# A change to a kernel

A Trainium2 kernel in raw Bass. Each change is traced through the code before it is run; then its result is given, and at the end why.

## The inputs

From the reference program:

~~~python
kernel_name = 'mk_metaformer_d2_conv_nhwc512_r4_d81c88'
~~~

The reference program's inputs, by name, type and shape:

~~~text
x: float32 [4, 32, 32, 128]
L0_conv_qkv_w: float32 [384, 128]
L0_conv_qkv_b: float32 [384]
L0_conv_proj_w: float32 [128, 128]
L0_conv_proj_b: float32 [128]
L0_ffn_router_w: float32 [128, 8]
L0_ffn_w1: float32 [8, 128, 256]
L0_ffn_w2: float32 [8, 256, 128]
L0_ffn_w3: float32 [8, 128, 256]
L1_conv_gamma: float32 [1, 1, 1, 128]
L1_conv_beta: float32 [1, 1, 1, 128]
L1_ffn_router_w: float32 [128, 8]
L1_ffn_router_b: float32 [8]
L1_ffn_w1: float32 [8, 128, 256]
L1_ffn_b1: float32 [8, 256]
L1_ffn_wg: float32 [8, 256, 256]
L1_ffn_bg: float32 [8, 256]
L1_ffn_wv: float32 [8, 256, 256]
L1_ffn_bv: float32 [8, 256]
L1_ffn_w2: float32 [8, 256, 128]
L1_ffn_b2: float32 [8, 128]
~~~

## The kernel

This version passes the check below. Parts that the changes do not touch are left out, as marked.

~~~python
import numpy as np
import concourse.bass as bass
from concourse import mybir
from contextlib import ExitStack
F32 = mybir.dt.float32
F32R = mybir.dt.float32r
BF16 = mybir.dt.bfloat16
I32, U32, U16 = mybir.dt.int32, mybir.dt.uint32, mybir.dt.uint16
ALU = mybir.AluOpType
ACT = mybir.ActivationFunctionType
AXIS_X = mybir.AxisListType.X
P = 128
TOKENS = 4 * 32 * 32
TILES = TOKENS // P
BLOCK = 512
BLOCKS = TOKENS // BLOCK
BT = BLOCK // P
WIN = 64
BW = BLOCK // WIN
HEADS, HD = 16, 8
HP = HEADS // 2
E, FF = 8, 256
FT = FF // P
UNITS = E * FT
GROUPS, MEMBERS = 4, 32
ATT_EPS, TOK_EPS, WHITEN_EPS = 1e-6, 1e-5, 1e-7
NEWTON_STEPS = 3
# ... lines 28 to 34 left out
    place = np.where(d[:, None] < half, n[None, :] // 8, n[None, :] % 8)
# ... lines 36 to 52 left out
def half_constants():
    one = np.uint16(0x3F80)
    return np.concatenate([np.eye(P), np.triu(np.ones((P, P)), 1), np.ones((P, P))], 1).astype(np.uint16) * one
REGION = TOKENS + P
REGION_ROWS = E * REGION + P
PAIRS = 2 * TOKENS
ROW, GATE_AT, PLACE_AT = 130, 128, 129
OUT_OF_RANGE = 1 << 20
FILL = 16
FILLS = -(-REGION_ROWS // (P * FILL))
UNIT = 8
MOE_GROUPS = (8, 16, 16, 31)
GROUP_AT = tuple(sum(MOE_GROUPS[:g]) for g in range(len(MOE_GROUPS)))
GROUP_MAX = max(MOE_GROUPS)
TILES_MOE = sum(MOE_GROUPS)
REGS = 8
RING = 16
YRING = 4
FLIGHTS = 8
CONST_AT, CONST_WIDTH = {}, 0
for _name, _table in constants().items():
    CONST_AT[_name] = (CONST_WIDTH, _table.shape[1])
    CONST_WIDTH += _table.shape[1]
SMALL_AT, SMALL_WIDTH = {}, 0
for _name, _width in (("qk_bias", 4), ("v_bias", P), ("proj_bias", P), ("router0", E), ("router1", E),
                      ("router1_bias", E), ("gamma", P), ("beta", P), ("b1", UNITS)):
    SMALL_AT[_name] = (SMALL_WIDTH, _width)
    SMALL_WIDTH += _width
PIECES = BLOCKS * BT
BLOCK_STEP = {"a_stats": -7, "a_y": -6, "T": -5, "Q": -4, "K": -3, "Q0": -3, "Kb0": -2, "Q1": -1, "Kb1": -1,
              "V0": 0, "Vm0": 1, "V1": 2, "Vm1": 3, "J": 7, "J_add": 7, "stats1": 7, "rows": 8, "turn": 9}
UNIT_STEP = {"logits": 10, "route": 11, "gates": 11, "place": 12, "list": 13}
PIECE_STEP = {"S": -1, "max": 0, "sub": 0, "exp": 0, "sum": 1, "norm": 1, "PT": 2, "O": 3}
PUT_STEP = 12
SPLIT_STEP = tuple(3 * e - 6 for e in range(E))
TILE0 = PIECES + 1
FOLD_AT, FOLD_GAP = TILE0 + 22, 5
RAW_AT = 31
WARM_PIECE, WARM_BLOCK, WARM_CHAIN = 8, 6, 3
COV_STEP = {"sum0": 0, "c_stats": 0, "yc": 1, "yturn": 2, "mean": 2, "cov": 3}
HEAD1 = {0: 0, 1: 1, 2: 2, 3: 3, 4: 8, 5: 10, 6: 16, 7: 18}
ROUTE1 = (3, 5, 16, 24)
PUT1 = {0: tuple([4] * 8), 1: tuple([6] * 8), 2: tuple(19 + j for j in range(8)), 3: tuple(27 + 2 * j for j in range(8))}
TILE1 = 8
ORDER = ("up", "Vm0", "Vm1", "J", "O", "S", "V0", "V1", "dn", "out", "xt", "ht", "T",
         "a_y", "Kb0", "Kb1", "rows", "route", "white", "max", "J_add", "sub", "sum", "Q", "K", "exp", "Q0", "Q1", "norm",
         "a_stats", "yc", "sum0", "stats1", "turn", "logits", "gates", "place", "list", "put",
         "PT", "split", "fold_w", "fold", "c_stats", "yturn", "mean", "cov")
def tile_steps(layer, at):
    for t in range(TILES_MOE):
        T = layer * TILES_MOE + t
        if t % 2 == 0:
            yield at[t] - 1, "xt", layer * PAIRS_MOE + t // 2
        yield at[t], "up", T
        yield at[t] + 1, "ht", T
        yield at[t] + 2, "dn", T
        yield at[t] + 2, "out", T
def first_layer():
    for n in range(BLOCKS):
        for name, s in BLOCK_STEP.items():
            yield BT * n + s, name, n
    for p in range(PIECES):
        for name, s in PIECE_STEP.items():
            yield p + s, name, p
    for u in range(len(MOE_GROUPS)):
        last = BT * (2 * u + 1)
        for name, s in UNIT_STEP.items():
            yield last + s, name, 2 * u + 1 if name == "logits" else u
        for j in range(UNIT):
            yield last + PUT_STEP + j, "put", u * UNIT + j
    for e in range(E):
        yield SPLIT_STEP[e], "split", e
        yield FOLD_AT + FOLD_GAP * e - 2, "fold_w", e
        yield FOLD_AT + FOLD_GAP * e, "fold", e
    yield from tile_steps(0, [TILE0 + t for t in range(TILES_MOE)])
def between():
    for i in range(BLOCKS):
        for name, s in COV_STEP.items():
            yield i + s, name, i
def second_layer():
    for i in range(BLOCKS):
        b, s, gap = BLOCKS + i, HEAD1[i], 1 if i >= 4 else 0
        yield s, "white", i
        yield s + gap + 0.1, "stats1", b
        yield s + 2 * gap + 0.2, "rows", b
        yield s + 1 + 3 * gap, "turn", b
        if b % 2:
            yield s + 1 + 4 * gap, "logits", b
    for u in range(len(MOE_GROUPS)):
        U, s = len(MOE_GROUPS) + u, ROUTE1[u]
        yield s, "route", U
        yield s, "gates", U
        yield s + (u > 0), "place", U
        yield s + (u > 0), "list", U
        for j in range(UNIT):
            yield PUT1[u][j], "put", U * UNIT + j
    yield from tile_steps(1, [TILE1 + t for t in range(TILES_MOE)])
def in_order(steps):
    return [(name, i) for _, _, i, name in sorted((s, ORDER.index(name), i, name) for s, name, i in steps)]
PAIRS_MOE = (TILES_MOE + 1) // 2
LAYER0, MIDDLE, LAYER1 = in_order(first_layer()), in_order(between()), in_order(second_layer())
PAIR_BANKS, COV_BANKS = (0, 4, 6), (4, 5, 6, 7)
UP_BANKS, WHITE_BANKS = (0, 7), (6, 4)
BANK = {"T": 3, "V0": 3, "V1": 3, "turn": 3, "O": 2, "J": 3, "logits": 2, "place": 2, "xt": 1, "ht": 5, "dn": 4, "fold": 6}
TURNS = {"S": PAIR_BANKS, "PT": PAIR_BANKS, "Q": PAIR_BANKS, "K": PAIR_BANKS, "up": UP_BANKS, "white": WHITE_BANKS,
         "yturn": COV_BANKS, "mean": COV_BANKS, "cov": COV_BANKS}
SIDE, NEWTON0, NEWTON1 = 3, 6, 7
def bank_fills():
    table, needs, filled, turn, pair_end, single_end = {}, {}, [0] * 8, {}, [0] * 8, [0] * 8
    for name, i in LAYER0 + MIDDLE + LAYER1:
        if name in TURNS:
            banks = TURNS[name]
            b = banks[turn.get(banks, 0) % len(banks)]
            turn[banks] = turn.get(banks, 0) + 1
        elif name in BANK:
            b = BANK[name]
        else:
            continue
        needs[name, i] = [(b, filled[b])] if filled[b] else []
        table[name, i] = (b, filled[b])
        filled[b] += 1
        if TURNS.get(name) is PAIR_BANKS:
            pair_end[b + 1] = filled[b]
            if single_end[b + 1]:
                needs[name, i].append((b + 1, single_end[b + 1]))
                single_end[b + 1] = 0
        elif b % 2:
            single_end[b] = filled[b]
            if pair_end[b]:
                needs[name, i].append((b - 1, pair_end[b]))
                pair_end[b] = 0
    return table, needs
FILL_OF, NEEDS = bank_fills()
def build(nc, x, const, halves, small, att_w, proj_w, w13, w2_0, w1gv, w2_1, gv_bias, b2, place, out):
    ctx = ExitStack()
    with ctx:
        def sb(name, shape, dt=F32):
            return ctx.enter_context(nc.sbuf_tensor(name, shape, dt))
        def sem(name):
            return ctx.enter_context(nc.semaphore(name))
        def after(engine, semaphore, count):
            if count > 0:
                engine.wait_ge(semaphore, count)
        X = sb("X", [P, TILES, P])
        C = sb("C", [P, CONST_WIDTH])
        S = sb("S", [P, SMALL_WIDTH])
        qkv_w = sb("qkv_w", [P, 5, P])
        wo = sb("wo", [P, P])
# ... lines 201 to 219 left out
        RAW = FT * (P + 2 * FF)
        spare = sb("spare", [P, UNIT * 2 * ROW])
# ... lines 222 to 253 left out
        with ExitStack() as attention:
            def asb(name, shape):
                return attention.enter_context(nc.sbuf_tensor(name, shape, F32))
            ya = asb("ya", [P, BT, P])
            yaT = [work[:, k, :] for k in (4, 5)]
            Q = asb("Q", [P, BLOCK])
            Kbd = asb("Kbd", [P, BW, 4, WIN])
            On = asb("On", [P, BLOCK])
            Sx = asb("Sx", [P, 3, HEADS * WIN])
            tq, tk = asb("tq", [P, 2, BLOCK]), asb("tk", [P, 2, BLOCK])
            kr = tk[:, 0, :]
            PT = asb("PT", [P, HP, P])
            Vm = asb("Vm", [P, BW, 4, HP * HD])
        fetched = sb("fetched", [P, 4, BT, 2 * P])
        rows_b = sb("rows_b", [P, UNIT, 2, ROW])
        yc = sb("yc", [P, 2, BT, P])
        matrices = sb("matrices", [P, 8, P])
        mean_c, cov, covd, sig, N1, tmpn = (matrices[:, k, :] for k in range(6))
        Pm = matrices[:, 6:8, :]
        N2, whiten = covd, cov
        brow = sb("brow", [1, P])
        def features(i):
            return Wh[0][:, i, :].bitcast(F32)
        def sx(p):
            k = p % BT
            return Sx[:, k, :] if k < 3 else spare[:, UNIT * ROW:UNIT * ROW + HEADS * WIN]
        def con(name):
            a, w = CONST_AT[name]
            return C[:, a:a + w]
        def par(name):
            a, w = SMALL_AT[name]
            return S[:, a:a + w]
        ident = con("ident")
        bank = ctx.enter_context(nc.psum_tensor("bank", [P, 8, 512], F32))
        bank_full = [sem(f"bank_full{b}") for b in range(8)]
        bank_free = [sem(f"bank_free{b}") for b in range(8)]
        ld_const, ld_small, ld_att, ld_x0, ld_x1, ld_gv, ld_place = (sem(f"ld_{n}") for n in (
            "const", "small", "att", "x0", "x1", "gv", "place"))
        ld_w2 = [sem(f"ld_w2_{l}") for l in range(2)]
        w13_slot = [sem(f"w13_slot{k}") for k in range(2)]
        ld_raw1 = sem("ld_raw1")
        setup, pad_sb, tables_sb = sem("setup"), sem("pad_sb"), sem("tables_sb")
        w0h, w0l, w1h = sem("w0h"), sem("w0l"), sem("w1h")
        w1_ready, share_sb = sem("w1_ready"), sem("share_sb")
        abias_ps, abias_sb = sem("abias_ps"), sem("abias_sb")
# ... lines 299 to 307 left out
        route, member_sb, diff_sb, exp_sb, gates_sb, where_sb, ends_sb, todo_sb = (sem(n) for n in (
            "route", "member_sb", "diff_sb", "exp_sb", "gates_sb", "where_sb", "ends_sb", "todo_sb"))
# ... lines 310 to 316 left out
        TRACE_STEP, FIRST_STEP = 10, 13
        region = [nc.dram_tensor(f"region{l}", (REGION_ROWS, ROW), F32).ap() for l in range(2)]
        results = [nc.dram_tensor(f"results{l}", (PAIRS, P), F32).ap() for l in range(2)]
        by_token = [r.rearrange("(p t k) d -> p t (k d)", p=P, k=2) for r in results]
        def xb(i):
            return X[:, i * BT:(i + 1) * BT, :]
        def over_tiles(row):
            return row.unsqueeze(1).to_broadcast([P, BT, P])
        def unit_rows(U):
            if U < len(MOE_GROUPS):
                return (rows_a, rowbuf[:, :, :].rearrange("p (j k) n -> p j k n", k=2), rows_a, rows_c)[U]
            return rows_b if U % 2 else rows_a
        def rows_reused(engine, U):
            last = {2: 0, 4: 2, 6: 4, 7: 5}.get(U)
            if last is not None:
                engine.wait_ge(sorted_in[last], sorted_count(last))
        def sorted_count(U):
            return 16 * (2 * UNIT + (E if U == len(MOE_GROUPS) - 1 else 0))
        block = ctx.enter_context(nc.Block())
        def wait_full(engine, name, i):
            b, k = FILL_OF[name, i]
            engine.wait_ge(bank_full[b], k + 1)
            return b
        def wait_freed(engine, name, i):
            b, k = FILL_OF[name, i]
            engine.wait_ge(bank_free[b], k + 1)
        def free(name, i):
            return bank_free[FILL_OF[name, i][0]]
        def layer_of(T):
            return T // TILES_MOE
        def wait_rows(engine, T):
            k = T % FLIGHTS
            per = [16 * (1 + layer_of(t)) for t in range(k, T + 1, FLIGHTS)]
            engine.wait_ge(row_in[k], sum(per))
        def wait_written(engine, T):
            engine.wait_ge(y_out[T % FLIGHTS], 16 * (T // FLIGHTS + 1))
        def tile_values(engine, T, what, top):
            layer, t = layer_of(T), T % TILES_MOE
            g = max(k for k, at in enumerate(GROUP_AT) if at <= t)
            first = t - GROUP_AT[g]
            _, values = nc.values_load_multi_w_load_instructions(
                todo[0:1, layer * len(MOE_GROUPS) + g, what, first:first + REGS], engines=(engine,), min_val=0,
                max_val=top, skip_runtime_bounds_check_because="the list is clamped where it is made")
            return values
        raw_at = [RAW_AT + FOLD_GAP * e for e in range(E)]
        def sp_tiles(sp, layer):
            for t in range(TILES_MOE):
                T, k = layer * TILES_MOE + t, (layer * TILES_MOE + t) % RING
                if t in GROUP_AT:
                    U = layer * len(MOE_GROUPS) + GROUP_AT.index(t)
                    if T == 0:
                        sp.wait_ge(sorted_in[1], sorted_count(1))
                    if t == 0:
                        sp.wait_ge(region_set[layer], 16 * (FILLS if layer else 1))
                    sp.wait_ge(sorted_in[U], sorted_count(U))
                    sp.wait_ge(todo_sb, U + 1)
# ... lines 373 to 379 left out
                if not layer and t in raw_at:
# ... lines 381 to 384 left out
                    else:
                        wait_full(sp, "fold", e - 1)
                    sp.dma_start(raw1, w1gv[e]).then_inc(ld_raw1, 16)
                sp.dma_start(rowbuf[:, k, :], region[layer][bass.ds(starts[t % REGS], P), :])\
# ... lines 389 to 394 left out
        def sp_fetch(sp, layer):
            for i in range(BLOCKS):
                f = layer * BLOCKS + i
                after(sp, x_sum, 2 * (f - 3))
                sp.dma_start(fetched[:, f % 4, :, :], by_token[layer][:, i * BT:(i + 1) * BT, :])\
                    .then_inc(fetched_in[f % 4], 16)
        @block.sync
        def _(sp):
# ... lines 403 to 407 left out
            sp.dma_start(half[:, :], halves).then_inc(ld_const, 16)
            sp.dma_start(place_c[:, :], place).then_inc(ld_place, 16)
            sp.dma_start(W2[0][:, :, :], w2_0).then_inc(ld_w2[0], 16)
            sp.dma_start(W2[1][:, :, :], w2_1).then_inc(ld_w2[1], 16)
# ... lines 412 to 430 left out
        def pool_power(s, i):
            pool = nc.gpsimd
            pool.wait_ge(var_sb[s], i + 1)
            after(pool, y_sb[s], BT * (i - 1))
            pool.tensor_tensor(rstd[s][:, i % 2, :], var[s][:, i % 2, :], con("minus_half"), ALU.pow).then_inc(rstd_sb[s], 1)
        def pool_step(name, i):
            pool = nc.gpsimd
            if name == "a_stats":
                pool_power("a", i)
            if name == "split":
                pool.wait_ge(w0h, i + 1)
                pool.tensor_tensor(Wl[0][:, i, :], raw0[:, i % 2, :], Wh[0][:, i, :].bitcast(F32), ALU.subtract)\
                    .then_inc(w0l, 1)
            if name == "T":
                if i == 0:
                    pool.wait_ge(abias_sb, 1)
                pool.wait_ge(y_sb["a"], BT * (i + 1))
                pool.tensor_tensor(xb(i), xb(i), over_tiles(att_bias[:, :]), ALU.add).then_inc(x_bias, 1)
            if name in ("Q0", "Q1"):
                h = int(name[1])
                at = slice(h * BLOCK // 2, (h + 1) * BLOCK // 2)
                wait_freed(pool, "Q", i)
                if i > 0:
                    wait_full(pool, "S", BT * i - 3 + 2 * h)
                pool.tensor_tensor(Q[:, at], tq[:, 0, at], tq[:, 1, at], ALU.add).then_inc(q_m, 1)
            if name == "K":
                wait_freed(pool, "K", i)
                pool.tensor_tensor(kr, tk[:, 0, :], tk[:, 1, :], ALU.add).then_inc(k_r, 1)
            if name == "norm":
                pool.wait_ge(p_rec, i + 1)
                p = sx(i).rearrange("p (h m) -> p h m", h=HEADS)
                pool.tensor_tensor(p, p, srec[:, i % BT, :].unsqueeze(2).to_broadcast([P, HEADS, WIN]), ALU.mult)\
                    .then_inc(p_nrm, 1)
            if name == "stats1":
                pool_power("m", i)
            if name == "c_stats":
                pool_power("c", i)
            if name == "route":
                if i == 0:
                    pool.wait_ge(ld_place, 16)
                rows_reused(pool, i)
                u = i % len(MOE_GROUPS)
                mine = place_c[:, u * 2 * UNIT:(u + 1) * 2 * UNIT].rearrange("p (t k) -> p t k", k=2)
                pool.tensor_copy(unit_rows(i)[:, :, :, PLACE_AT].bitcast(U32), mine).then_inc(place_sb, 1)
            if name == "put":
                pool_put(i // UNIT, i % UNIT)
            if name == "out":
                T, layer = i, layer_of(i)
                wait_freed(pool, "dn", T)
                if T >= FLIGHTS:
                    wait_written(pool, T - FLIGHTS)
# ... lines 482 to 529 left out
        def pair_width(q):
            first = 2 * (q % PAIRS_MOE)
            return P * (min(TILES_MOE, first + 2) - first)
        def act_step(name, i):
            act = nc.scalar
            if name == "split":
                act.wait_ge(w13_slot[i % 2], 16 * (i // 2 + 1))
                act.activation(Wh[0][:, i, :], raw0[:, i % 2, :], ACT.Copy).then_inc(w0h, 1)
            if name == "fold":
                b = wait_full(act, "fold", i)
                act.activation(Wh[1][:, i, :], bank[:, b, :], ACT.Copy).then_inc(w1h, 1)
            if name == "a_y":
                act.wait_ge(nmr_sb["a"], i + 1)
# ... lines 543 to 547 left out
            if name == "T":
                b = wait_full(act, "T", i)
                act.activation(yaT[i % 2], bank[:, b, :], ACT.Copy).then_inc(free("T", i), 1)
            if name in ("Vm0", "Vm1"):
                v = "V" + name[2]
                b, h = wait_full(act, v, i), BW // 2
                half_w = slice(int(name[2]) * h, int(name[2]) * h + h)
                for j in range(4):
                    act.activation(Vm[:, half_w, j, :].rearrange("p w (q j c) -> p w q j c", q=2, j=4)[:, :, :, j, :],
                                   bank[:, b, 0:h * WIN].rearrange("p (w q j c) -> p w q j c", w=h, q=2, j=4)[:, :, :, j, :],
                                   ACT.Copy).then_inc(free(v, i) if j == 3 else v_sb, 1)
            if name in ("Kb0", "Kb1"):
                h = int(name[2])
                act.wait_ge(k_r, i + 1)
                if i > 0:
                    wait_full(act, "S", BT * i - 3 + 2 * h)
                half_w = slice(h * BW // 2, (h + 1) * BW // 2)
                for j in range(4):
                    act.activation(Kbd[:, half_w, j, :], kr.rearrange("p (w m) -> p w m", w=BW)[:, half_w, :], ACT.Copy,
                                   scale=con("in_quad")[:, j:j + 1]).then_inc(k_bd, 1)
            if name == "exp":
                wait_freed(act, "S", i)
                act.activation(sx(i), sx(i), ACT.Exp).then_inc(p_exp, 1)
            if name == "PT":
                b = wait_full(act, "PT", i)
                act.activation(PT[:, :, :].rearrange("p a n -> p (a n)"),
                               bank[:, b:b + 2, :].rearrange("p b n -> p (b n)"), ACT.Copy).then_inc(free("PT", i), 1)
            if name == "O":
                k, b = i % BT, wait_full(act, "O", i)
                act.activation(On[:, k * P:(k + 1) * P], bank[:, b, 0:P], ACT.Copy).then_inc(free("O", i), 1)
            if name == "rows":
                u, rows = i // 2, unit_rows(i // 2)
                act.wait_ge(nmr_sb["m"], i + 1)
                if i % 2 == 0:
                    rows_reused(act, u)
                at = BT * (i % 2)
                for k in range(BT):
                    act.activation(rows[:, at + k, 0, 0:P], X[:, (i % BLOCKS) * BT + k, :], ACT.Identity,
                                   bias=nmr["m"][:, i % 2, k:k + 1], scale=rstd["m"][:, i % 2, k:k + 1]).then_inc(y_sb["m"], 1)
                act.wait_ge(y_sb["m"], BT * (i + 1))
                act.activation(rows[:, at:at + BT, 1, 0:P], rows[:, at:at + BT, 0, 0:P], ACT.Copy).then_inc(twin_sb, 1)
            if name == "turn":
                b = wait_full(act, "turn", i)
                act.activation(yT[:, i % 2, :], bank[:, b, :], ACT.Copy).then_inc(free("turn", i), 1)
            if name == "gates":
                act.wait_ge(diff_sb, 2 * i + 2)
                act.activation(expo[:, :, :], expo[:, :, :], ACT.Exp).then_inc(exp_sb, 1)
            if name == "xt":
                w, bias = pair_width(i), float(i // PAIRS_MOE)
                b = wait_full(act, "xt", i)
                if bias:
                    act.activation(xh[:, i % 2, 0:w], bank[:, b, 0:w], ACT.Identity, bias=bias).then_inc(xh_sb, 1)
                else:
                    act.activation(xh[:, i % 2, 0:w], bank[:, b, 0:w], ACT.Copy).then_inc(xh_sb, 1)
            if name == "up":
                b = wait_full(act, "up", i)
                if i >= 2:
                    wait_freed(act, "up", i - 2)
                act.activation(sg[:, i % 2, :], bank[:, b, 0:FF], ACT.Silu).then_inc(sg_sb, 1)
            if name == "ht":
                b = wait_full(act, "ht", i)
                if i >= 2:
                    wait_full(act, "dn", i - 2)
                act.activation(hT[:, i % 2, :], bank[:, b, 0:FF], ACT.Copy).then_inc(free("ht", i), 1)
            if name == "dn" and layer_of(i) == 0:
                b = wait_full(act, "dn", i)
                if i >= YRING:
                    wait_written(act, i - YRING)
                act.activation(ysb[:, i % YRING, :], bank[:, b, 0:P], ACT.Copy).then_inc(free("dn", i), 1)
            if name == "yc":
                act.wait_ge(nmr_sb["c"], i + 1)
                if i >= 2:
                    wait_full(act, "cov", i - 2)
                for k in range(BT):
                    act.activation(yc[:, i % 2, k, :], X[:, i * BT + k, :], ACT.Identity, bias=nmr["c"][:, i % 2, k:k + 1],
                                   scale=rstd["c"][:, i % 2, k:k + 1]).then_inc(y_sb["c"], 1)
            if name == "yturn":
                b = wait_full(act, "yturn", i)
                act.activation(features(i), bank[:, b, :], ACT.Copy).then_inc(free("yturn", i), 1)
        @block.scalar
        def _(act):
            act.dma_start(qkv_w[:, :, :], att_w).then_inc(ld_att, 16)
            act.dma_start(S[:, :], small).then_inc(ld_small, 16)
            act.dma_start(wo[:, :], proj_w).then_inc(ld_att, 16)
            act.wait_ge(ld_const, 32)
            act.wait_ge(setup, 1)
            for name, i in LAYER0:
                act_step(name, i)
            for name, i in MIDDLE:
                act_step(name, i)
            for name, i in LAYER1:
                act_step(name, i)
        routed = [0]
        def mark(ins):
            ins.then_inc(route, 1)
            routed[0] += 1
            return routed[0]
        def hold(count_):
            nc.vector.wait_ge(route, count_)
        def over_experts(row):
            return row.unsqueeze(2).to_broadcast([P, UNIT, E])
        def pick_first(values, best, first, k):
            v = nc.vector
            hold(mark(v.tensor_reduce(best[:, :], values[:, :, :], AXIS_X, ALU.max)))
            hold(mark(v.tensor_tensor(won[:, :, :], values[:, :, :], over_experts(best[:, :]), ALU.is_equal)))
            hold(mark(v.tensor_tensor(won[:, :, :], won[:, :, :],
                                      con("first_wins").unsqueeze(1).to_broadcast([P, UNIT, E]), ALU.mult)))
            hold(mark(v.tensor_reduce(first[:, :], won[:, :, :], AXIS_X, ALU.max)))
            hold(mark(v.tensor_tensor(chosen[:, :, k, :], won[:, :, :], over_experts(first[:, :]), ALU.is_equal)))
        def dve_norm(s, i, block_, eps_):
            dve, v = nc.vector, nc.vector
            for k in range(BT):
                v.bn_stats(stats[s][:, k, :], X[:, block_ * BT + k, :]).then_inc(st[s], 1)
            for k in range(BT):
                dve.wait_ge(st[s], i * BT + k + 1)
                v.bn_aggr(mv[s][:, i % 2, k, :], stats[s][:, k, :]).then_inc(mv_sb[s], 1)
            dve.wait_ge(mv_sb[s], BT * (i + 1))
            after(dve, rstd_sb[s], i - 1)
            v.tensor_scalar(var[s][:, i % 2, :], mv[s][:, i % 2, :, 1], eps_, None, ALU.add).then_inc(var_sb[s], 1)
        def dve_shift(s, i):
            dve = nc.vector
            dve.wait_ge(rstd_sb[s], i + 1)
            nc.vector.scalar_tensor_tensor(out=nmr[s][:, i % 2, :], in0=mv[s][:, i % 2, :, 0], scalar=-1.0, in1=rstd[s][:, i % 2, :],
                                           op0=ALU.mult, op1=ALU.mult).then_inc(nmr_sb[s], 1)
        def rotate(name, i, dst, col, done):
            b, dve = wait_full(nc.vector, name, i), nc.vector
            for h in range(2):
                table = con("rope")[:, (col + h) * WIN:(col + h + 1) * WIN].unsqueeze(1).to_broadcast([P, BW, WIN])
                nc.vector.scalar_tensor_tensor(
                    out=dst[:, h, :].rearrange("p (w m) -> p w m", w=BW),
                    in0=bank[:, b + h, :].rearrange("p (w m) -> p w m", w=BW),
                    scalar=par("qk_bias")[:, col + h:col + h + 1], in1=table, op0=ALU.add, op1=ALU.mult)\
                    .then_inc(free(name, i) if h else done, 1)
        def dve_step(name, i):
            dve, v = nc.vector, nc.vector
            if name == "fold_w":
                dve_fold(i)
            if name == "fold":
                b = FILL_OF["fold", i][0]
                dve.wait_ge(w1h, i + 1)
                v.tensor_tensor(Wl[1][:, i, :], bank[:, b, :], Wh[1][:, i, :].bitcast(F32), ALU.subtract)\
                    .then_inc(free("fold", i), 1)
            if name == "a_stats":
                if i == 1:
                    dve.wait_ge(ld_x1, 16)
                dve_norm("a", i, i, ATT_EPS)
            if name == "a_y":
                dve_shift("a", i)
                if i == 0:
                    dve.wait_ge(ld_small, 16)
                    dve.wait_ge(abias_ps, 1)
                    v.tensor_tensor(att_bias[:, :], bank[:, SIDE, 0:P], par("proj_bias"), ALU.add).then_inc(abias_sb, 1)
            if name == "Q":
                after(dve, q_m, 2 * i)
                rotate("Q", i, tq, 0, q_t)
            if name == "K":
                after(dve, k_bd, 8 * i)
                rotate("K", i, tk, 2, k_t)
            if name == "max":
                b = wait_full(dve, "S", i)
                v.tensor_reduce(smax[:, i % BT, :], bank[:, b:b + 2, :].rearrange("p b (h m) -> p (b h) m", m=WIN),
                                AXIS_X, ALU.max).then_inc(s_max, 1)
            if name == "sub":
                b = FILL_OF["S", i][0]
                dve.wait_ge(s_max, i + 1)
                if i >= BT:
                    wait_full(dve, "PT", i - BT)
                v.tensor_tensor(sx(i).rearrange("p (h m) -> p h m", h=HEADS),
                                bank[:, b:b + 2, :].rearrange("p b (h m) -> p (b h) m", m=WIN),
                                smax[:, i % BT, :].unsqueeze(2).to_broadcast([P, HEADS, WIN]), ALU.subtract)\
                    .then_inc(free("S", i), 1)
            if name == "sum":
                dve.wait_ge(p_exp, i + 1)
                v.tensor_reduce(ssum[:, i % BT, :], sx(i).rearrange("p (h m) -> p h m", h=HEADS), AXIS_X, ALU.add)\
                    .then_inc(p_sum, 1)
                dve.wait_ge(p_sum, i + 1)
                after(dve, p_nrm, i - BT + 1)
                v.reciprocal(srec[:, i % BT, :], ssum[:, i % BT, :]).then_inc(p_rec, 1)
            if name == "J_add":
                dve.wait_ge(x_bias, i + 1)
                b = wait_full(dve, "J", i)
                v.tensor_tensor(xb(i), xb(i), bank[:, b, :].rearrange("p (t c) -> p t c", t=BT), ALU.add)\
                    .then_inc(free("J", i), 1)
            if name == "white":
                b = wait_full(dve, "white", i)
                v.tensor_tensor(xb(i), xb(i), bank[:, b, :].rearrange("p (t c) -> p t c", t=BT), ALU.add)\
                    .then_inc(free("white", i), 1)
            if name == "stats1":
                wait_freed(dve, "white" if i >= BLOCKS else "J", i % BLOCKS)
                dve_norm("m", i, i % BLOCKS, TOK_EPS)
            if name == "rows":
                dve_shift("m", i)
            if name == "route":
                dve_route(i)
            if name == "place":
                dve_place(i)
            if name == "list":
                dve_list(i)
            if name == "xt":
                w, bias, b = pair_width(i), i // PAIRS_MOE, FILL_OF["xt", i][0]
                dve.wait_ge(xh_sb, i + 1)
                high = xh[:, i % 2, 0:w].bitcast(F32)
                if bias:
                    v.scalar_tensor_tensor(out=xl[:, i % 2, 0:w], in0=bank[:, b, 0:w], scalar=float(bias), in1=high,
                                           op0=ALU.add, op1=ALU.subtract).then_inc(free("xt", i), 1)
                else:
                    v.tensor_tensor(xl[:, i % 2, 0:w], bank[:, b, 0:w], high, ALU.subtract).then_inc(free("xt", i), 1)
            if name == "up":
                b = FILL_OF["up", i][0]
                dve.wait_ge(sg_sb, i + 1)
                if i >= 2:
                    wait_full(dve, "ht", i - 2)
                v.scalar_tensor_tensor(out=hh[:, i % 2, :], in0=sg[:, i % 2, :],
                                       scalar=rowbuf[:, i % RING, GATE_AT:GATE_AT + 1], in1=bank[:, b, FF:2 * FF],
                                       op0=ALU.mult, op1=ALU.mult).then_inc(free("up", i), 1)
            if name == "dn" and layer_of(i) == 1:
                b = wait_full(dve, "dn", i)
                wait_rows(dve, i)
                wait_written(dve, i - YRING)
                v.scalar_tensor_tensor(out=ysb[:, i % YRING, :], in0=b2buf[:, i % RING, :],
                                       scalar=rowbuf[:, i % RING, GATE_AT:GATE_AT + 1], in1=bank[:, b, 0:P],
                                       op0=ALU.mult, op1=ALU.add).then_inc(free("dn", i), 1)
            if name == "sum0":
                dve_sum(i)
# ... lines 772 to 776 left out
            if name == "mean":
                b = wait_full(dve, "mean", i)
                if i == 0:
                    dve.wait_ge(means_set, 2)
# ... lines 781 to 784 left out
                v.tensor_tensor(yc[:, i % 2, :, :], yc[:, i % 2, :, :], over_tiles(bank[:, b, 0:P]), ALU.subtract)\
                    .then_inc(free("mean", i), 1)
            if name == "cov":
                b = wait_full(dve, "cov", i)
                if i > 0:
                    wait_freed(dve, "cov", i - 1)
                v.tensor_tensor(cov_acc[:, :], cov_acc[:, :], bank[:, b, 0:P], ALU.add).then_inc(free("cov", i), 1)
        def dve_sum(f):
            dve, i = nc.vector, f % BLOCKS
            dve.wait_ge(fetched_in[f % 4], 16 * (f // 4 + 1))
            for k in range(2):
                if k:
                    dve.wait_ge(x_sum, 2 * f + 1)
                nc.vector.tensor_tensor(xb(i), xb(i), fetched[:, f % 4, :, k * P:(k + 1) * P], ALU.add).then_inc(x_sum, 1)
# ... lines 799 to 815 left out
        def dve_route(U):
            dve, v = nc.vector, nc.vector
            layer, u = U // len(MOE_GROUPS), U % len(MOE_GROUPS)
            b = wait_full(dve, "logits", 2 * U + 1)
            logits = bank[:, b, 0:UNIT * E].rearrange("p (t e) -> p t e", t=UNIT)
            if U == 0:
                dve.wait_ge(tables_sb, 9)
            if layer:
                v.tensor_tensor(lg1[:, :, :], logits, par("router1_bias").unsqueeze(1).to_broadcast([P, UNIT, E]),
                                ALU.add).then_inc(free("logits", 2 * U + 1), 1)
            else:
                v.tensor_copy(lg1[:, :, :], logits).then_inc(free("logits", 2 * U + 1), 1)
            wait_freed(dve, "logits", 2 * U + 1)
            pick_first(lg1, top1, first1, 0)
            hold(mark(v.scalar_tensor_tensor(out=lg2[:, :, :], in0=chosen[:, :, 0, :], scalar=-1e30,
# ... lines 831 to 837 left out
        def dve_place(U):
            dve, v = nc.vector, nc.vector
            layer, u = U // len(MOE_GROUPS), U % len(MOE_GROUPS)
            b = wait_full(dve, "place", U)
            table = bank[:, b, 0:(UNIT + 1) * E].rearrange("p (t e) -> p t e", e=E)
            v.tensor_tensor(prefix_q[:, :, :], table[:, 0:UNIT, :], base_e[:, :].unsqueeze(1).to_broadcast([P, UNIT, E]),
                            ALU.add)
            v.tensor_tensor(count[:, layer, (u + 1) % 2, :], count[:, layer, u % 2, :], table[:, UNIT, :], ALU.add)\
                .then_inc(free("place", U), 1)
            wait_freed(dve, "place", U)
            if U == len(MOE_GROUPS) - 1:
                hold(mark(v.tensor_tensor(base_e[:, :], count[:, 0, (u + 1) % 2, :], con("region_end"), ALU.add)))
# ... lines 850 to 899 left out
        def _(dve):
# ... lines 901 to 908 left out
            def link(ins):
                ins.then_inc(newton, 1)
                step[0] += 1
                dve.wait_ge(newton, step[0])
# ... lines 913 to 917 left out
            scale = (1.0 - WHITEN_EPS) / (TOKENS - 1.0)
            wait_freed(dve, "cov", BLOCKS - 1)
            link(nc.vector.scalar_tensor_tensor(out=tmpn, in0=cov_acc[:, :], scalar=scale, in1=con("same_group"),
                                                op0=ALU.mult, op1=ALU.mult))
# ... lines 922 to 927 left out
            link(nc.vector.tensor_tensor(cov, cov, tmpn, ALU.add))
            nc.vector.tensor_tensor(covd, cov, ident, ALU.mult).then_inc(centre_d, 1)
            dve.wait_ge(centre_d, 1)
            link(nc.vector.tensor_reduce(diag[:, :], covd, AXIS_X, ALU.add))
# ... lines 932 to 960 left out
        def pe_claim(name, i):
            for b, count_ in NEEDS[name, i]:
                nc.tensor.wait_ge(bank_free[b], count_)
            return FILL_OF[name, i][0]
        def warm(b, n):
            for _ in range(n):
                nc.tensor.matmul(bank[:, b, 0:3 * P], before_b, half[:, :].bitcast(BF16), start=True, stop=True)
        def fill_done(name, i):
            return bank_full[FILL_OF[name, i][0]]
        def pe_step(name, i):
# ... lines 971 to 979 left out
            if name in ("Q", "K"):
                b, w = pe_claim(name, i), 0 if name == "Q" else 2
                wait_freed(pe, "T", i)
                mm(bank[:, b, :], qkv_w[:, w, :], yaT[i % 2], start=True, stop=True)
                mm(bank[:, b + 1, :], qkv_w[:, w + 1, :], yaT[i % 2], start=True, stop=True).then_inc(fill_done(name, i), 1)
            if name in ("V0", "V1"):
                b, first = pe_claim(name, i), int(name[1]) * BW // 2
# ... lines 987 to 992 left out
            if name == "S":
# ... lines 994 to 997 left out
                for h in range(2):
                    if h:
                        pe.wait_ge(s_half, i + 1)
                    for g in (h, h + 2):
                        r = slice(32 * g, 32 * g + 32)
                        for w in range(2):
                            t = (2 * k + w) * WIN
                            last = mm(bank[w * WIN:(w + 1) * WIN, b + g // 2, h * 256:(h + 1) * 256],
                                      Q[r, t:t + WIN], Kbd[r, 2 * k + w, :, :].rearrange("p j m -> p (j m)"),
                                      start=True, stop=True)
                    last.then_inc(fill_done(name, i) if h else s_half, 1)
            if name == "PT":
                b = pe_claim(name, i)
# ... lines 1011 to 1014 left out
                                               sx(i)[:, a * P:(a + 1) * P], ident)
                last.then_inc(fill_done(name, i), 1)
            if name == "O":
                n, k, b = i // BT, i % BT, pe_claim(name, i)
                wait_freed(pe, "PT", i)
                if k % 2 == 0:
                    pe.wait_ge(v_sb, 6 * n + 3 * (k // 2 + 1))
                    wait_freed(pe, f"V{k // 2}", n)
                for w in range(2):
                    for j in range(4):
                        for q in range(2):
                            for hh_ in range(2):
                                r, o = slice(64 * hh_, 64 * hh_ + 64), 32 * (2 * hh_ + q)
                                last = mm(bank[o:o + 32, b, w * WIN:(w + 1) * WIN],
                                          Vm[r, 2 * k + w, j, q * 32:(q + 1) * 32],
                                          PT[r, 4 * q + j, w * WIN:(w + 1) * WIN], start=(j == 0), stop=(j == 3))
                last.then_inc(fill_done(name, i), 1)
            if name == "J":
                b = pe_claim("J", i)
                for k in range(BT):
                    wait_freed(pe, "O", BT * i + k)
                    last = mm(bank[:, b, k * P:(k + 1) * P], On[:, k * P:(k + 1) * P], wo[:, :], start=True, stop=True)
                last.then_inc(fill_done("J", i), 1)
            if name == "white":
                b = pe_claim("white", i)
                if i == 0:
                    pe.wait_ge(brow_sb, 1)
                warm(b, WARM_BLOCK)
                for k in range(BT):
                    o = bank[:, b, k * P:(k + 1) * P]
                    mm(o, features(i)[:, k * P:(k + 1) * P], whiten, start=True, stop=False)
                    last = mm(o, ident[0:1, 0:1].to_broadcast([1, P]), brow[:, :], start=False, stop=True)
                last.then_inc(fill_done("white", i), 1)
            if name == "turn":
                b, rows, at = pe_claim("turn", i), unit_rows(i // 2), BT * (i % 2)
                if i >= BLOCKS:
                    warm(b, WARM_BLOCK)
                pe.wait_ge(y_sb["m"], BT * (i + 1))
                for k in range(BT):
                    last = nc.tensor.transpose(bank[:, b, k * P:(k + 1) * P], rows[:, at + k, 0, 0:P], ident)
                last.then_inc(fill_done("turn", i), 1)
            if name == "logits":
                b = pe_claim("logits", i)
                for j in range(UNIT):
                    if j % BT == 0:
                        wait_freed(pe, "turn", i - 1 + j // BT)
                    last = mm(bank[:, b, j * E:(j + 1) * E], yT[:, j // BT, (j % BT) * P:(j % BT + 1) * P],
                              par(f"router{i // BLOCKS}"), start=True, stop=True)
                last.then_inc(fill_done("logits", i), 1)
            if name == "place":
                b = pe_claim("place", i)
# ... lines 1066 to 1068 left out
                for k in range(1, UNIT + 1):
                    last = mm(bank[:, b, k * E:(UNIT + 1) * E], ones_b, m[:, 0:(UNIT + 1 - k) * E], start=False,
                              stop=(k == UNIT))
                last.then_inc(fill_done("place", i), 1)
            if name == "xt":
                b, first = pe_claim("xt", i), (i // PAIRS_MOE) * TILES_MOE + 2 * (i % PAIRS_MOE)
                for k in range(pair_width(i) // P):
                    wait_rows(pe, first + k)
                    last = nc.tensor.transpose(bank[:, b, k * P:(k + 1) * P], rowbuf[:, (first + k) % RING, 0:P], ident)
                last.then_inc(fill_done("xt", i), 1)
            if name == "up":
                layer, t = layer_of(i), i % TILES_MOE
# ... lines 1081 to 1087 left out
                if i == TILES_MOE:
                    wait_freed(pe, "fold", E - 1)
                b, pair = pe_claim("up", i), layer * PAIRS_MOE + t // 2
                wait_freed(pe, "xt", pair)
                wh, wl = (w[layer][:, bass.ds(experts[i], 1), :].rearrange("p a n -> p (a n)") for w in (Wh, Wl))
                at = slice((t % 2) * P, (t % 2 + 1) * P)
                high, low = xh[:, pair % 2, at], xl[:, pair % 2, at]
                mm(bank[:, b, :], low, wh, start=True, stop=False)
                mm(bank[:, b, :], high, wh, start=False, stop=False)
                mm(bank[:, b, :], high, wl, start=False, stop=True).then_inc(fill_done("up", i), 1)
            if name == "ht":
                b = pe_claim("ht", i)
                wait_freed(pe, "up", i)
                for ft in range(FT):
                    last = nc.tensor.transpose(bank[:, b, ft * P:(ft + 1) * P], hh[:, i % 2, ft * P:(ft + 1) * P], ident)
                last.then_inc(fill_done("ht", i), 1)
            if name == "dn":
                layer, b = layer_of(i), pe_claim("dn", i)
                if i % TILES_MOE == 0:
                    pe.wait_ge(ld_w2[layer], 16)
                wait_freed(pe, "ht", i)
                for ft in range(FT):
                    last = mm(bank[:, b, 0:P], hT[:, i % 2, ft * P:(ft + 1) * P],
                              W2[layer][:, bass.ds(experts[i] * FT + ft, 1), :].rearrange("p a n -> p (a n)"),
                              start=(ft == 0), stop=(ft == FT - 1))
                last.then_inc(fill_done("dn", i), 1)
            if name == "yturn":
                b = pe_claim("yturn", i)
                warm(b, WARM_BLOCK)
                pe.wait_ge(y_sb["c"], BT * (i + 1))
                for k in range(BT):
                    last = nc.tensor.transpose(bank[:, b, k * P:(k + 1) * P], yc[:, i % 2, k, :], ident)
                last.then_inc(fill_done("yturn", i), 1)
            if name == "mean":
                b = pe_claim("mean", i)
                for k in range(BT):
                    last = mm(bank[:, b, 0:P], con("block_mean"), yc[:, i % 2, k, :], start=(k == 0), stop=(k == BT - 1))
                last.then_inc(fill_done("mean", i), 1)
            if name == "cov":
                b = pe_claim("cov", i)
                warm(b, WARM_BLOCK)
                wait_freed(pe, "mean", i)
                for k in range(BT):
                    y = yc[:, i % 2, k, :]
                    last = mm(bank[:, b, 0:P], y, y, start=(k == 0), stop=(k == BT - 1))
                last.then_inc(fill_done("cov", i), 1)
        def pe_fold(e):
            pe, mm = nc.tensor, nc.tensor.matmul
            b = pe_claim("fold", e)
            pe.wait_ge(w1_ready, (FT + 2) * (e + 1))
            pe.wait_ge(share_sb, 2)
            for ht in range(FT):
                mm(bank[:, b, :], raw1[:, ht * P:(ht + 1) * P], raw1[:, FF + ht * 2 * FF:FF + (ht + 1) * 2 * FF],
                   start=(ht == 0), stop=False)
            mm(bank[:, b, :], ident[0:E, e:e + 1].to_broadcast([E, P]), gv_row, start=False, stop=True)\
                .then_inc(fill_done("fold", e), 1)
        @block.tensor
        def _(pe):
            mm = nc.tensor.matmul
            pe.wait_ge(ld_small, 16)
            pe.wait_ge(ld_att, 32)
            mm(bank[:, SIDE, 0:P], par("v_bias"), wo[:, :], start=True, stop=True).then_inc(abias_ps, 1)
            pe.wait_ge(ld_const, 32)
            pe.wait_ge(abias_sb, 1)
# ... lines 1152 to 1181 left out
def _tokens(x):
    return x.reshape(8, 8, 2, 2, 8, 2, P).transpose(5, 1, 4, 0, 3, 2, 6).reshape(P, TILES, P)
def _image(y):
    return y.reshape(2, 8, 8, 8, 2, 2, P).transpose(3, 1, 5, 4, 2, 0, 6).reshape(4, 32, 32, P)
def _columns(width, at, **arrays):
    table = np.zeros((P, width), np.float32)
    for name, a in arrays.items():
        col, w = at[name]
        table[:a.shape[0], col:col + w] = a
    return table
# ... lines 1192 to 1222 left out
def kernel(**inputs):
    import concourse.bacc as bacc
    from concourse.bass_utils import run_bass_kernel_spmd
    arrays = {k: np.ascontiguousarray(v) for k, v in _layout({k: np.asarray(v) for k, v in inputs.items()}).items()}
    nc = bacc.Bacc("TRN2", target_bir_lowering=False, num_devices=1)
    aps = {k: nc.dram_tensor(f"{k}_dram", v.shape, mybir.dt.from_np(v.dtype), kind="ExternalInput").ap() for k, v in arrays.items()}
    out = nc.dram_tensor("out_dram", (P, TILES, P), F32, kind="ExternalOutput").ap()
    build(nc, out=out, **aps)
    r = run_bass_kernel_spmd(nc, [{f"{k}_dram": v for k, v in arrays.items()}], core_ids=[0])
    return _image(r.results[0]["out_dram"])
~~~

## The check

Each version is built for the chip and then run in the instruction-level simulator with its race detector on. The run must end, and the outputs must be finite and agree with the reference within bounds. A version can fail by a data race, a semaphore race, a deadlock, NaN or inf, wrong values, a read of memory that it has not written, or a refusal by the build. The simulator fills memory that was never written with NaN and refuses most reads of bytes that still belong to an earlier tile.

## Change 1, to the kernel above

~~~diff
--- before.py
+++ after.py
@@ -79,8 +79,8 @@
     SMALL_AT[_name] = (SMALL_WIDTH, _width)
     SMALL_WIDTH += _width
 PIECES = BLOCKS * BT
-BLOCK_STEP = {"a_stats": -7, "a_y": -6, "T": -5, "Q": -4, "K": -3, "Q0": -3, "Kb0": -2, "Q1": -1, "Kb1": -1,
-              "V0": 0, "Vm0": 1, "V1": 2, "Vm1": 3, "J": 7, "J_add": 7, "stats1": 7, "rows": 8, "turn": 9}
+BLOCK_STEP = {"a_stats": -8, "a_y": -7, "T": -6, "Q": -5, "Q_turn": -4, "K": -4, "K_turn": -3, "Q0": -3, "Kb0": -2,
+              "Q1": -1, "Kb1": -1, "V0": 0, "Vm0": 1, "V1": 2, "Vm1": 3, "J": 7, "stats1": 7, "rows": 8, "turn": 9}
 UNIT_STEP = {"logits": 10, "route": 11, "gates": 11, "place": 12, "list": 13}
 PIECE_STEP = {"S": -1, "max": 0, "sub": 0, "exp": 0, "sum": 1, "norm": 1, "PT": 2, "O": 3}
 PUT_STEP = 12
@@ -94,10 +94,10 @@
 ROUTE1 = (3, 5, 16, 24)
 PUT1 = {0: tuple([4] * 8), 1: tuple([6] * 8), 2: tuple(19 + j for j in range(8)), 3: tuple(27 + 2 * j for j in range(8))}
 TILE1 = 8
-ORDER = ("up", "Vm0", "Vm1", "J", "O", "S", "V0", "V1", "dn", "out", "xt", "ht", "T",
-         "a_y", "Kb0", "Kb1", "rows", "route", "white", "max", "J_add", "sub", "sum", "Q", "K", "exp", "Q0", "Q1", "norm",
-         "a_stats", "yc", "sum0", "stats1", "turn", "logits", "gates", "place", "list", "put",
-         "PT", "split", "fold_w", "fold", "c_stats", "yturn", "mean", "cov")
+ORDER = ("up", "Vm0", "Vm1", "O", "S", "J", "V0", "V1", "dn", "out", "xt", "ht",
+         "a_y", "Kb0", "Kb1", "rows", "route", "white", "max", "sub", "stats1", "a_stats", "Q_turn", "K_turn", "sum", "exp",
+         "Q0", "Q1", "norm", "yc", "sum0", "T", "turn", "logits", "gates", "place", "list", "put",
+         "PT", "Q", "K", "split", "fold_w", "fold", "c_stats", "yturn", "mean", "cov")
 def tile_steps(layer, at):
     for t in range(TILES_MOE):
         T = layer * TILES_MOE + t
@@ -151,11 +151,10 @@
     return [(name, i) for _, _, i, name in sorted((s, ORDER.index(name), i, name) for s, name, i in steps)]
 PAIRS_MOE = (TILES_MOE + 1) // 2
 LAYER0, MIDDLE, LAYER1 = in_order(first_layer()), in_order(between()), in_order(second_layer())
-PAIR_BANKS, COV_BANKS = (0, 4, 6), (4, 5, 6, 7)
-UP_BANKS, WHITE_BANKS = (0, 7), (6, 4)
-BANK = {"T": 3, "V0": 3, "V1": 3, "turn": 3, "O": 2, "J": 3, "logits": 2, "place": 2, "xt": 1, "ht": 5, "dn": 4, "fold": 6}
-TURNS = {"S": PAIR_BANKS, "PT": PAIR_BANKS, "Q": PAIR_BANKS, "K": PAIR_BANKS, "up": UP_BANKS, "white": WHITE_BANKS,
-         "yturn": COV_BANKS, "mean": COV_BANKS, "cov": COV_BANKS}
+PAIRED = {"S": (0, 4), "PT": (6,), "Q": (6,), "K": (6,)}
+COV_BANKS, UP_BANKS, WHITE_BANKS = (4, 5, 6, 7), (0, 7), (6, 4)
+BANK = {"T": 2, "V0": 3, "V1": 3, "turn": 3, "O": 2, "J": 3, "logits": 2, "place": 2, "xt": 1, "ht": 5, "dn": 4, "fold": 6}
+TURNS = {**PAIRED, "up": UP_BANKS, "white": WHITE_BANKS, "yturn": COV_BANKS, "mean": COV_BANKS, "cov": COV_BANKS}
 SIDE, NEWTON0, NEWTON1 = 3, 6, 7
 def bank_fills():
     table, needs, filled, turn, pair_end, single_end = {}, {}, [0] * 8, {}, [0] * 8, [0] * 8
@@ -171,7 +170,7 @@
         needs[name, i] = [(b, filled[b])] if filled[b] else []
         table[name, i] = (b, filled[b])
         filled[b] += 1
-        if TURNS.get(name) is PAIR_BANKS:
+        if name in PAIRED:
             pair_end[b + 1] = filled[b]
             if single_end[b + 1]:
                 needs[name, i].append((b + 1, single_end[b + 1]))
@@ -453,7 +452,7 @@
                 if i > 0:
                     wait_full(pool, "S", BT * i - 3 + 2 * h)
                 pool.tensor_tensor(Q[:, at], tq[:, 0, at], tq[:, 1, at], ALU.add).then_inc(q_m, 1)
-            if name == "K":
+            if name == "K_turn":
                 wait_freed(pool, "K", i)
                 pool.tensor_tensor(kr, tk[:, 0, :], tk[:, 1, :], ALU.add).then_inc(k_r, 1)
             if name == "norm":
@@ -697,10 +696,10 @@
                     dve.wait_ge(ld_small, 16)
                     dve.wait_ge(abias_ps, 1)
                     v.tensor_tensor(att_bias[:, :], bank[:, SIDE, 0:P], par("proj_bias"), ALU.add).then_inc(abias_sb, 1)
-            if name == "Q":
+            if name == "Q_turn":
                 after(dve, q_m, 2 * i)
                 rotate("Q", i, tq, 0, q_t)
-            if name == "K":
+            if name == "K_turn":
                 after(dve, k_bd, 8 * i)
                 rotate("K", i, tk, 2, k_t)
             if name == "max":
@@ -723,7 +722,7 @@
                 dve.wait_ge(p_sum, i + 1)
                 after(dve, p_nrm, i - BT + 1)
                 v.reciprocal(srec[:, i % BT, :], ssum[:, i % BT, :]).then_inc(p_rec, 1)
-            if name == "J_add":
+            if name == "J":
                 dve.wait_ge(x_bias, i + 1)
                 b = wait_full(dve, "J", i)
                 v.tensor_tensor(xb(i), xb(i), bank[:, b, :].rearrange("p (t c) -> p t c", t=BT), ALU.add)\
~~~

### Trace

1. Hunks, in diff order.
 - `BLOCK_STEP`: front stages move one step earlier (a_stats -8, a_y -7, T -6, Q -5). K moves to -4. New names `Q_turn` -4 and `K_turn` -3. `J_add` is dropped, and J stays at 7.
 - `ORDER`: J moves from before O to after `"O", "S"`. T moves late, Q and K go after PT, and stats1 and a_stats go earlier. `Q_turn` and `K_turn` come before sum.
 - Banks: `PAIRED` gives S banks 0/1 and 4/5, and gives PT, Q and K banks 6/7. T goes from bank 3 to bank 2.
 - `bank_fills`: the pair test becomes `if name in PAIRED`.
 - Pool: the `kr` sum runs under `K_turn`.
 - DVE: the rotations run under `Q_turn` and `K_turn` (tq, tk, q_t, k_t), and the add of J runs under `J`, at the ORDER place of J.

2. Names. Does each new name have a producer and a position? `Q_turn` and `K_turn` are in both `BLOCK_STEP` and `ORDER`, so `ORDER.index` finds them. `wait_full(nc.vector, name, i)` in `rotate` still receives "Q" and "K", which have entries in `FILL_OF`. `Q_turn` itself is in neither `TURNS` nor `BANK`, so it hits `continue`. ACT has no branch for J, and no printed line still uses `J_add`.

3. Banks 6/7, block n. PE fills Q at step 4n-5 and K at 4n-4. PT for piece p falls at step p+2.
 - Can PT at 4n-4 be claimed? It needs Q(n) freed, which DVE does in `Q_turn` at 4n-4, before PT in ORDER. Beside the fill of Q(n), `Q_turn` needs only q_m 2n, from Q1(n-1) at step 4n-5.
 - K(n) then follows PT at 4n-4, and ACT frees that PT in its own PT step.
 - PT at 4n-3 needs K(n) freed, which `K_turn` at 4n-3 does first; its k_bd 8n comes from Kb1(n-1) at 4n-5.

 Each release stands before its claim, so this cycle of fills moves.

4. S on two pairs. S(p) is filled at step p-1 and needs `sub` of p-2, which runs at step p-2. For p=16, S sits at step 15 and needs sub(14) at step 14, which is earlier.

5. yaT reuse. ACT T(i) overwrites `yaT[i % 2]` at step 4i-6. The last reader of that half is V1(i-2), also at 4i-6, with V1 ahead of T in ORDER. The Trainium skill states that TensorE matmuls start and complete in program order, so the bank_full count that T raises follows those reads, and `wait_full(act, "T", i)` holds the write back.

6. T on bank 2, which it now shares with O, logits and place. Claims use the running count `filled[b]`, so each fill waits for every earlier release. O and T are released by ACT. logits is released by DVE in `dve_route`: `v.tensor_copy(lg1[:, :, :], logits).then_inc(free("logits", 2 * U + 1), 1)`. place is released by DVE in `dve_place`. The counts agree whichever engine releases, since two fills of the bank are never open at once. T(5) at step 14 stands before logits(1) in ORDER, so ACT can free it first.

7. logits and O, unit u=0. last = 4·1 = 4, so logits(1) is at step 14 and route(0) at step 15. Step 15 also has O(12), because 12+3=15; S(16); and J(2), because 4·2+7=15. Bank 2 fills ahead of O(12) are O(0..11), twelve; T(0..5), six (steps -6 to 14); and logits(1), one. place(0) only comes at step 16. O(12) is therefore fill 19 and its claim is `bank_free[2] >= 19`. The nineteenth release is the copy in `dve_route(0)`.

8. Does DVE reach `route` before it needs anything from behind that claim? In the new ORDER at step 15, J (after `"O", "S"`) precedes route, so DVE meets J(2) first. There it executes `b = wait_full(dve, "J", i)`. Bank 3 fills before J(2) are V0 four (steps 0, 4, 8, 12), V1 four (2, 6, 10, 14), J two and turn two (9, 13). That makes 12, so the wait is for `bank_full[3] >= 13`, which only PE's J(2) raises with `last.then_inc(fill_done("J", i), 1)`.

9. Where is PE then? Its step 15 runs O(12), S(16), J(2). It stands in `pe_claim("O", 12)` on `nc.tensor.wait_ge(bank_free[b], count_)`, waiting for 19, while only 18 releases are possible without `dve_route(0)`. So PE O(12) waits for DVE route(0). DVE route(0) is queued behind DVE J(2), and DVE J(2) waits for PE J(2), which is queued behind PE O(12). That closes a cycle.

10. Could another release reach 19? ACT frees one per O and per T. O(12) is not filled, and T(6) is at step 18, behind it. `wait_freed` only waits. Besides the DVE release of place, whose fill place(0) only comes at step 16, nothing else printed increments `bank_free[2]`, and the logits fill can be released only by the DVE copy. Engine queues do not skip waits. The Trainium skill allows TensorE to pull LDWEIGHTS ahead of in-flight matmuls, but MATMULs keep program order, so J(2) cannot overtake O(12).

11. Why the earlier order did not close. On PE, J stood before O, and on DVE `route` stood before `J_add`; either alone breaks the loop. Here J follows O on PE and precedes route on DVE, so both breaks are gone.

12. Other trips. For u=1, route(1) is at 23 with O(20) and J(4), the same shape. For u=3, route is at 39 while O(31) ended at 34, so that one would be clear. The PE driver loop (lines 1152 to 1181), the tail of `dve_route` and part of `dve_step` are left out. The printed ACT driver walks LAYER0 in `in_order`, and the printed branches give the waits used above.

13. Weighing. Banks 6/7, S pairs and yaT reuse are closed by their waits, and no unordered access was found before step 15. The cycle at step 15 does not depend on timing. Forecast: PE and DVE wait on each other for ever, from O(12), route(0) and J(2).

Verdict before the run: it deadlocks (chance of passing: 4 in 100).

### Result

The version failed with a data race.

~~~text
RaceCondition: Single-core race (core 0)
READ(On) without proper synchronization with prior op WRITE(On) which is Activation instruction #81, but this READ is only synchronized with Activation instructions through #80.
Prior Instruction I-3531 : ACT Activation wait:S[bank_full2]>=9 out=[dt.float32@On_set:[[512, 128], [1, 128]]] in=[dt.float32@bank_set+1024:[[4096, 128], [1, 128]], 0, 1, 0] func=ActivationFunctionType.Copy  update:S[bank_free2]++1
Current Instruction I-8526 :  PE Matmult wait:S[bank_free2]>=4 out=[dt.float32@bank_set+1536:[[4096, 128], [1, 128]]] in=[dt.float32@wo_set:[[128, 128], [1, 128]], dt.float32@On_set:[[512, 128], [1, 128]]] start_tensor_calc=True stop_tensor_calc=True tile_size=(128, 128) tile_position=(0, 0) 
~~~

## Trying a fix

PE's J(0) read columns 0 to 127 of On after ACT instruction #81 wrote them; PE is synchronised only through #80. Bank 2 fills run T(0), T(1), T(2), O(0), O(1), O(2), O(3), T(3), O(4). Thus `bank_free2>=4` on the matmul means O(0) is released, and `bank_full2>=9` on the copy means O(4) is filled. Both pieces use k=0 of the single buffer On. J(0) and O(4) share step 7; the changed ORDER line places J after O and S, so O(4) may overwrite O(0) before J(0) reads it. A repair must put J(i)'s reads ahead of fill O(4i+4), which holds back the copy. Moving J alone does this for every block; waiting for O(4) would only confirm the lost data. It also opens the step 9 cycle.

~~~diff
--- before.py
+++ after.py
@@ -95,5 +95,5 @@
 PUT1 = {0: tuple([4] * 8), 1: tuple([6] * 8), 2: tuple(19 + j for j in range(8)), 3: tuple(27 + 2 * j for j in range(8))}
 TILE1 = 8
-ORDER = ("up", "Vm0", "Vm1", "O", "S", "J", "V0", "V1", "dn", "out", "xt", "ht",
+ORDER = ("up", "Vm0", "Vm1", "J", "O", "S", "V0", "V1", "dn", "out", "xt", "ht",
          "a_y", "Kb0", "Kb1", "rows", "route", "white", "max", "sub", "stats1", "a_stats", "Q_turn", "K_turn", "sum", "exp",
          "Q0", "Q1", "norm", "yc", "sum0", "T", "turn", "logits", "gates", "place", "list", "put",
~~~

PE now issues J(i) before O(4i+4), so ACT's wait for that O fill protects On. J(2) also precedes O(12), while DVE adds J(2) and then reaches route(0), so the earlier cycle is open. J claims bank 3 after Vm1, which ACT reaches first in the step. Fill numbers are regenerated from the same order. The remaining risk is a left-out wait around T on bank 2 or the moved statistics, hidden until now. Chance of passing: 82 in 100.

The patched version passed the check.

The run confirms that the patched version passes with J ahead of O; the patched version was not run on a chip. The patch cures the fault: each read of `On` is issued before the fill that permits the overwrite. It gives up J's place behind O and S, so those fills queue behind J's waits. The "must" in the fix section is too strong. A wait on ACT for J(i)'s `bank_full` count before the copy of O(4i+4) would also order the overwrite after the reads, and a second `On` buffer would remove the overwrite. Either would leave the cycle of step 9. No run tested that cycle alone.

## Why change 1 failed

The rule comes from the code and the message: a copy held only by its own fill is ordered after an earlier read by PE only if PE issues that read before the fill. Before the change J came first on PE, so the next O fill implied that J's reads were done. The Trainium skill's overview says engines are ordered only by semaphores, so a chip could multiply block 1's data as block 0's.

The trace in hindsight. No step visited `On`. Step 1 recorded that J moves behind O, and step 11 treated that swap only as a broken deadlock guard, without asking what J reads. Step 13's "no unordered access was found before step 15" missed the meeting of O(4) and J(0) at step 7. The write `On[:, k * P:(k + 1) * P]` with `k, b = i % BT`, the single `On` buffer, and the steps 4+3 and 0+7 would have shown it.

The cycle at step 15 does recount: the counts in steps 7 and 8, 19 releases of bank 2 and 12 earlier fills of bank 3, hold. That hang is likely a second fault, but no run showed it, since the checker stopped at the race. The patched version does not have it, because PE reaches J(2) before O(12). The error was ranking it first without tracing the data buffers of the moved stage.

To carry over. When a reorder moves a consumer behind the next fill on the same engine, check every buffer that it reads and that the work released by that fill rewrites: the writer's wait on that fill may have been the only thing that kept the overwrite behind the read.
